# A change to a kernel

A Trainium2 kernel in Tile for eight cores. Each change is traced through the code before it is run; then its result is given, and at the end why.

## The inputs

From the reference program:

~~~python
kernel_name = 'mk_seq_preln_d1_jaxref_r8_2951e1'
_drawn_inputs = setup_float32
def setup_float32(seed: int=0):
    np.random.seed(seed)
    _w = jnp.asarray
    def _L0_attn_setup():
        import jax, jax.numpy as jnp
        import numpy as np
        DIM = 128
        HEADS = 16
        DIM_HEAD = 64
        SCALE = 16.0
        EPS = 1e-05
        def layernorm(x, g):
            mean = jnp.mean(x, axis=-1, keepdims=True)
            var = jnp.var(x, axis=-1, keepdims=True)
            return (x - mean) * jax.lax.rsqrt(var + EPS) * g
        def l2norm(t):
            return t / jnp.maximum(jnp.linalg.norm(t, axis=-1, keepdims=True), 1e-12)
        key = jax.random.key(0)
        ks = jax.random.split(key, 5)
        inner = HEADS * DIM_HEAD
        x = jax.random.normal(ks[0], (2, 256, DIM), dtype=jnp.float32)
        Wq = jax.random.normal(ks[1], (inner, DIM), dtype=jnp.float32) * 0.02
        Wkv = jax.random.normal(ks[2], (2 * DIM_HEAD, DIM), dtype=jnp.float32) * 0.02
        Wout = jax.random.normal(ks[3], (DIM, inner), dtype=jnp.float32) * 0.02
        g1 = jnp.ones((DIM,), dtype=jnp.float32)
        g2 = jnp.ones((DIM,), dtype=jnp.float32)
        return {'x': x, 'g1': g1, 'Wq': Wq, 'Wkv': Wkv, 'Wout': Wout, 'g2': g2}
    _L0_attn_in = _L0_attn_setup()
    def _L0_ffn_setup():
        import jax, jax.numpy as jnp
        import numpy as np
        import math
        N_EXP = 8
        TOP_K = 2
        CAPACITY_FACTOR = 1.25
        def _capacity(num_tokens):
            cap = math.floor(TOP_K * CAPACITY_FACTOR * num_tokens / N_EXP)
            cap += cap % 2
            return int(cap)
        key = jax.random.key(0)
        k1, k2, k3, k4 = jax.random.split(key, 4)
        B, C, d = (4, 128, 128)
        x = jax.random.normal(k1, (B, C, d), dtype=jnp.float32)
        w_g = jax.random.normal(k2, (d, N_EXP), dtype=jnp.float32) * 0.02
        c_fc = jax.random.normal(k3, (N_EXP, d, 4 * d), dtype=jnp.float32) * 0.02
        c_proj = jax.random.normal(k4, (N_EXP, 4 * d, d), dtype=jnp.float32) * 0.02
        return {'x': x, 'w_g': w_g, 'c_fc': c_fc, 'c_proj': c_proj}
    _L0_ffn_in = _L0_ffn_setup()
    _d = {'L0_attn_x': _L0_attn_in['x'], 'L0_attn_g1': _L0_attn_in['g1'], 'L0_attn_Wq': _L0_attn_in['Wq'], 'L0_attn_Wkv': _L0_attn_in['Wkv'], 'L0_attn_Wout': _L0_attn_in['Wout'], 'L0_attn_g2': _L0_attn_in['g2'], 'L0_ffn_w_g': _L0_ffn_in['w_g'], 'L0_ffn_c_fc': _L0_ffn_in['c_fc'], 'L0_ffn_c_proj': _L0_ffn_in['c_proj']}
    _x0 = _d['L0_attn_x']
    _d['L0_attn_x'] = jax.random.normal(jax.random.fold_in(jax.random.key(0), 1), (8, 512, 128), dtype=_x0.dtype)
    del _x0
    return _d
def setup_float32(seed=0):
    import zlib
    import numpy as np
    out = dict(_drawn_inputs(seed))
    spreads = {'L0_attn_g1': (1.0, 0.2), 'L0_attn_g2': (1.0, 0.2)}
    factors = {}
    for name, (base, spread) in spreads.items():
        noise = np.random.default_rng([zlib.crc32(name.encode()), seed]).standard_normal(out[name].shape)
        drawn = base * np.exp(spread * noise) if base else spread * noise
        out[name] = jnp.asarray(drawn.astype(out[name].dtype))
    for name, factor in factors.items():
        out[name] = (out[name] * factor).astype(out[name].dtype)
    return out
def setup_inputs():
    return {k: jnp.asarray(v).astype(jnp.bfloat16) for k, v in setup_float32(0).items()}
~~~

## The kernel

This version passes the check below. Lines that stand in the diff are not repeated here, as marked.

~~~python
import numpy as np
import ml_dtypes
from concourse import mybir
# ... lines 4 to 33 stand in the diff
    pid = nc.sync.partition_id()
# ... lines 35 to 289 stand in the diff
~~~

## The check

Each version is built for the chip and then run in the instruction-level simulator with its race detector on. The run must end, and the outputs must be finite and agree with the reference within bounds. A version can fail by a data race, a semaphore race, a deadlock, NaN or inf, wrong values, a read of memory that it has not written, or a refusal by the build. The simulator fills memory that was never written with NaN and refuses most reads of bytes that still belong to an earlier tile. Tile gives a tile its slot at its first write; tiles of one tag take their slots in the order in which the code first writes them, while other ready work may be reordered; a deadlock over slots is found when the kernel is built. The race detector takes semaphore waits and drains, with what follows from them, as order. Queue order serves between TensorE's matmuls and transposes, except in the row-tile case below; on another engine it does not order a compute instruction's write after an earlier compute instruction's read, whatever the distance. It also counts as data races, when nothing orders them, two engines on one PSUM bank and 32-partition quadrant, reads included; two matmuls from different row tiles of one tiling mode into one bank and quadrant; and two Pool instructions in which different Q7 cores both read or both write the same 16 partitions, the cores being counted from each operand's start partition. A wait on an engine's compute instruction covers its earlier compute instructions. Most reads of SBUF or PSUM bytes last written under another tensor's name are refused, padding included.

## Change 1, to the kernel above

~~~diff
--- before.py
+++ after.py
@@ -4,30 +4,39 @@
 import concourse.bass as bass
 BF = mybir.dt.bfloat16
 F32 = mybir.dt.float32
+I32 = mybir.dt.int32
+U32 = mybir.dt.uint32
 AF = mybir.ActivationFunctionType
 OP = mybir.AluOpType
 AX = mybir.AxisListType
 EPS = 1e-5
 CAP = 1280.0
 G8 = [list(range(8))]
+S32 = float(2.0 ** 32)
+LN2 = float(np.log(2.0))
+ORDER = (3, 2, 1, 0)
 def input_shard_spec():
     return {"L0_attn_x": (("core_a", "core_b", "hbm"), None, None)}
-def _consts():
+def _sel():
+    sel = np.zeros((32, 8, 128))
+    for h in range(16):
+        for k in (h, 16 + h):
+            sel[k, h // 2, (h % 2) * 64:(h % 2) * 64 + 64] = 1
+    return sel.reshape(32, 1024).astype(ml_dtypes.bfloat16)
+def _ctab():
     p = np.arange(128)
     ident = np.eye(128)
     tri = (p[None, :] >= p[:, None]).astype(np.float32)
     ones = np.ones((128, 128))
+    bd = (p[:, None] // 64 == p[None, :] // 64).astype(np.float32)
     bo = (p[:, None] // 64 == np.arange(2)[None, :]).astype(np.float32)
-    sel = np.zeros((128, 8, 128))
-    for h in range(16):
-        sel[h, h // 2, (h % 2) * 64:(h % 2) * 64 + 64] = 1
-        sel[16 + h, h // 2, (h % 2) * 64:(h % 2) * 64 + 64] = 1
-    return np.concatenate([ident, tri, ones, sel.reshape(128, 1024), bo], 1).astype(ml_dtypes.bfloat16)
+    return np.concatenate([ident, tri, ones, bd, bo], 1).astype(ml_dtypes.bfloat16)
 def kernel(tc, ins, outs):
     nc = tc.nc
     x = ins["L0_attn_x"]
     out = outs[0]
-    ctab = nc.inline_tensor(_consts(), name="ctab")
+    ctab = nc.inline_tensor(_ctab(), name="ctab")
+    seltab = nc.inline_tensor(_sel(), name="seltab")
     c = np.arange(8)
     lt = np.repeat((c[None, :] < c[:, None]).astype(np.float32)[:, :, None], 128, 2)
     lttab = nc.inline_tensor(lt, name="lttab")
@@ -35,255 +44,415 @@
     with (
         tc.sbuf_pool(name="cst", bufs=1) as cst,
         tc.sbuf_pool(name="wrk", bufs=2) as wrk,
-        tc.psum_pool(name="ps2", bufs=2) as ps2,
-        tc.psum_pool(name="ps1", bufs=4) as ps1,
+        tc.psum_pool(name="pss", bufs=2) as pss,
+        tc.psum_pool(name="psv", bufs=1) as psv,
+        tc.psum_pool(name="psm", bufs=2) as psm,
+        tc.manual_schedule(),
     ):
-        xs = cst.tile([128, 4, 128], BF, name="xs")
-        nc.sync.dma_start(out=xs[:], in_=x[0].rearrange("(b p) d -> p b d", p=128))
-        C = cst.tile([128, 1410], BF, name="C")
-        nc.scalar.dma_start(out=C[:], in_=ctab[:, :])
-        wq = cst.tile([128, 8, 128], BF, name="wq")
-        nc.sync.dma_start(out=wq[:], in_=ins["L0_attn_Wq"][:, :].rearrange("(c p) d -> p c d", p=128))
-        wkv = cst.tile([128, 128], BF, name="wkv")
-        nc.scalar.dma_start(out=wkv[:], in_=ins["L0_attn_Wkv"][:, :])
-        g1 = cst.tile([128, 1], BF, name="g1")
-        nc.gpsimd.dma_start(out=g1[:], in_=ins["L0_attn_g1"][:].unsqueeze(1))
-        wo = cst.tile([128, 1024], BF, name="wo")
-        nc.gpsimd.dma_start(out=wo[:], in_=ins["L0_attn_Wout"][:, :])
-        g2 = cst.tile([128, 128], BF, name="g2")
-        nc.gpsimd.dma_start(out=g2[:], in_=ins["L0_attn_g2"][:].partition_broadcast(128))
-        wg = cst.tile([128, 8], BF, name="wg")
-        nc.gpsimd.dma_start(out=wg[:], in_=ins["L0_ffn_w_g"][:, :])
-        L0 = cst.tile([8, 128], F32, name="L0")
-        nc.sync.dma_start(out=L0[:], in_=lttab[bass.ds(pid, 1)].rearrange("a c m -> (a c) m"))
-        fc = cst.tile([128, 8, 512], BF, name="fc")
-        nc.sync.dma_start(out=fc[:], in_=ins["L0_ffn_c_fc"][:, :, :].rearrange("e d f -> d e f"))
-        pj = cst.tile([128, 8, 4, 128], BF, name="pj")
-        nc.sync.dma_start(out=pj[:], in_=ins["L0_ffn_c_proj"][:, :, :].rearrange("e (p c) d -> p e c d", c=4))
-        nc.scalar.preload_act_table_set("natural_log_exp_and_others")
-        ident = C[:, 0:128]
-        tri = C[:, 128:256]
-        ones = C[:, 256:384]
-        sel = C[0:32, 384:1408].rearrange("p (a b) -> p a b", a=8)
-        bo = C[:, 1408:1410]
-        ones8 = cst.tile([8, 128], F32, name="ones8")
-        nc.vector.memset(ones8[:], 1.0)
-        g1f = cst.tile([128, 1], F32, name="g1f")
-        nc.vector.tensor_copy(g1f[:], g1[:])
-        def bank(shape, dt, name):
-            return ps1.tile(shape, dt, name=name, tag="b1")
-        wqT = cst.tile([128, 8, 128], BF, name="wqT")
-        woT = cst.tile([128, 8, 128], BF, name="woT")
-        kvT = cst.tile([128, 128], BF, name="kvT")
-        for src, dst in ((lambda i: wq[:, i, :], wqT), (lambda i: wo[:, i * 128:(i + 1) * 128], woT)):
-            t = bank([128, 8, 128], BF, "wt")
-            for i in range(8):
-                nc.tensor.transpose(t[:, i, :], src(i), ident)
-            nc.vector.tensor_copy(dst[:], t[:])
-        t = bank([128, 128], BF, "wt2")
-        nc.tensor.transpose(t[:], wkv[:], ident)
-        nc.vector.tensor_copy(kvT[:], t[:])
-        def ln_stats(src, blks, name, fold):
-            st = wrk.tile([128, blks, 6], F32, name=name + "s")
-            mv = wrk.tile([128, blks, 2], F32, name=name + "m")
-            for b in range(blks):
-                nc.vector.bn_stats(st[:, b, :], src(b))
-                nc.vector.bn_aggr(mv[:, b, :], st[:, b, :])
-            r = wrk.tile([128, blks], F32, name=name + "r")
-            if fold:
-                nc.vector.tensor_scalar(r[:], mv[:, :, 1], 1.0 + EPS, EPS * EPS, OP.mult, OP.add)
-            else:
-                nc.vector.tensor_scalar(r[:], mv[:, :, 1], EPS, None, OP.add)
-            nc.scalar.activation(r[:], r[:], AF.Ln)
-            nc.scalar.activation(r[:], r[:], AF.Exp, scale=-0.5)
-            return mv, r
-        mv, r = ln_stats(lambda b: xs[:, b, :], 4, "l0", True)
-        xn = wrk.tile([128, 4, 128], BF, name="xn")
-        for b in range(4):
-            nc.vector.tensor_scalar(xn[:, b, :], xs[:, b, :], mv[:, b, 0:1], r[:, b:b + 1], OP.subtract, OP.mult)
-        t = bank([128, 4, 128], BF, "xnt")
-        for b in range(4):
-            nc.tensor.transpose(t[:, b, :], xn[:, b, :], ident)
-        xnT = cst.tile([128, 4, 128], BF, name="xnT")
-        nc.vector.tensor_scalar(xnT[:], t[:], g1f[:], None, OP.mult)
-        kp = bank([128, 4, 128], F32, "kp")
-        for b in range(4):
-            nc.tensor.matmul(kp[:, b, :], lhsT=xnT[:, b, :], rhs=kvT[:], start=True, stop=True)
-        va = cst.tile([128, 4, 65], BF, name="va")
-        nc.vector.memset(va[:, :, 64:65], 1.0)
-        nc.vector.tensor_copy(va[:, :, 0:64], kp[:, :, 64:128])
-        ks = wrk.tile([128, 4, 64], F32, name="ks")
-        nc.scalar.activation(ks[:], kp[:, :, 0:64], AF.Square)
-        kss = wrk.tile([128, 4], F32, name="kss")
-        nc.vector.tensor_reduce(kss[:], ks[:], AX.X, OP.add)
-        S32 = float(2.0 ** 32)
-        bq = cst.tile([128, 2], F32, name="bq")
-        nc.vector.memset(bq[:, 0:1], 16.0 * float(np.log(2.0)))
-        nc.vector.memset(bq[:, 1:2], 20.0 * float(np.log(2.0)))
-        def rnorm(dst, src, pre, bcol):
-            nc.vector.tensor_scalar(dst, src, pre, 1e-24, OP.mult, OP.max)
-            nc.scalar.activation(dst, dst, AF.Ln, scale=S32)
-            nc.scalar.activation(dst, dst, AF.Exp, scale=-0.5, bias=bq[:, bcol:bcol + 1])
-        kr = wrk.tile([128, 4], F32, name="kr")
-        rnorm(kr[:], kss[:], 1.0, 0)
-        kn = wrk.tile([128, 4, 2, 64], BF, name="kn")
-        for b in range(4):
-            for u in range(2):
-                nc.vector.tensor_scalar(kn[:, b, u, :], kp[:, b, 0:64], kr[:, b:b + 1], None, OP.mult)
-        t = bank([128, 4, 128], BF, "knt")
-        for b in range(4):
-            nc.tensor.transpose(t[:, b, :], kn[:, b].rearrange("p a d -> p (a d)"), ident)
-        kT = cst.tile([128, 4, 128], BF, name="kT")
-        nc.vector.tensor_copy(kT[:], t[:])
-        x1 = cst.tile([128, 4, 128], F32, name="x1")
-        x2T = cst.tile([128, 4, 128], BF, name="x2T")
-        lg = cst.tile([128, 4, 8], F32, name="lg")
-        for i in (3, 2, 1, 0):
-            qT = wrk.tile([128, 8, 128], BF, name="qT")
-            sq = wrk.tile([128, 8, 128], BF, name="sq")
-            for g in range(2):
-                qp = bank([128, 4, 128], F32, "qp")
-                for u in range(4):
-                    nc.tensor.matmul(qp[:, u, :], lhsT=wqT[:, 4 * g + u, :], rhs=xnT[:, i, :], start=True, stop=True)
-                nc.scalar.activation(sq[:, 4 * g:4 * g + 4, :], qp[:], AF.Square)
-                nc.vector.tensor_copy(qT[:, 4 * g:4 * g + 4, :], qp[:])
-            ss = bank([128, 16], F32, "ss")
-            for u in range(8):
-                nc.tensor.matmul(ss[:, 2 * u:2 * u + 2], lhsT=sq[:, u, :], rhs=bo, start=True, stop=True)
-            rq = wrk.tile([128, 16], F32, name="rq")
-            rnorm(rq[:], ss[:], 256.0, 1)
-            rr = wrk.tile([128, 32], BF, name="rr")
-            nc.vector.tensor_copy(rr[:, 0:16], rq[:])
-            nc.vector.tensor_tensor(rr[:, 16:32], rq[:], rr[:, 0:16], OP.subtract)
-            t = bank([32, 128], BF, "rrt")
-            nc.tensor.transpose(t[:], rr[:], ident)
-            rT = wrk.tile([32, 128], BF, name="rT")
-            nc.vector.tensor_copy(rT[:], t[:])
-            qn = wrk.tile([128, 8, 128], BF, name="qn")
-            for g in range(2):
-                rb = bank([128, 4, 128], F32, "rb")
-                for u in range(4):
-                    nc.tensor.matmul(rb[:, u, :], lhsT=sel[:, 4 * g + u, :], rhs=rT[:], start=True, stop=True)
-                nc.vector.tensor_tensor(qn[:, 4 * g:4 * g + 4, :], qT[:, 4 * g:4 * g + 4, :], rb[:], OP.mult)
-            pT = wrk.tile([128, 4, 2, 2, 4, 128], BF, name="pT")
-            for j in range(i + 1):
-                for g in range(2):
-                    s = ps2.tile([128, 2, 512], F32, name="s", tag="s")
-                    for par in range(2):
-                        lo = 64 * par
-                        nc.tensor.matmul(
-                            s[:, par, :], lhsT=kT[lo:lo + 64, j, :],
-                            rhs=qn[lo:lo + 64, 4 * g:4 * g + 4, :].rearrange("p a t -> p (a t)"),
-                            start=True, stop=True)
-                    nc.scalar.activation(pT[:, j, g].rearrange("p a b t -> p (a b t)"),
-                                         s[:].rearrange("p a n -> p (a n)"), AF.Exp, scale=16.0)
-                    if j == i:
-                        nc.gpsimd.affine_select(
-                            out=pT[:, j, g].rearrange("p a b t -> p (a b) t"),
-                            in_=pT[:, j, g].rearrange("p a b t -> p (a b) t"),
-                            pattern=[[0, 8], [1, 128]], compare_op=OP.is_ge, fill=0.0,
-                            base=0, channel_multiplier=-1)
-            on = wrk.tile([128, 16, 64], BF, name="on")
-            for h0, nh in ((0, 6), (6, 6), (12, 4)):
-                pv = bank([128, 6, 65], F32, "pv")
-                for h in range(h0, h0 + nh):
-                    pr, par = h // 2, h % 2
-                    for j in range(i + 1):
-                        nc.tensor.matmul(pv[:, h - h0, :], lhsT=pT[:, j, pr // 4, par, pr % 4, :],
-                                         rhs=va[:, j, :], start=(j == 0), stop=(j == i))
-                rz = wrk.tile([128, 6, 1], F32, name="rz")
-                nc.vector.reciprocal(rz[:, 0:nh, :], pv[:, 0:nh, 64:65])
-                nc.vector.tensor_tensor(on[:, h0:h0 + nh, :], pv[:, 0:nh, 0:64],
-                                        rz[:, 0:nh, :].to_broadcast([128, nh, 64]), OP.mult)
-            t = bank([128, 8, 128], BF, "ont")
-            onf = on[:].rearrange("p h d -> p (h d)")
-            for u in range(8):
-                nc.tensor.transpose(t[:, u, :], onf[:, u * 128:(u + 1) * 128], ident)
-            oT = wrk.tile([128, 8, 128], BF, name="oT")
-            nc.vector.tensor_copy(oT[:], t[:])
-            ao = bank([128, 128], F32, "ao")
-            for u in range(8):
-                nc.tensor.matmul(ao[:], lhsT=oT[:, u, :], rhs=woT[:, u, :], start=(u == 0), stop=(u == 7))
-            mv, r = ln_stats(lambda b: ao[:], 1, "l1", False)
-            tt = wrk.tile([128, 128], F32, name="tt")
-            nc.vector.scalar_tensor_tensor(tt[:], ao[:], mv[:, 0, 0:1], g2[:], OP.subtract, OP.mult)
-            nc.vector.scalar_tensor_tensor(x1[:, i, :], tt[:], r[:, 0:1], xs[:, i, :], OP.mult, OP.add)
-            mv, r = ln_stats(lambda b: x1[:, i, :], 1, "l2", False)
-            x2 = wrk.tile([128, 128], BF, name="x2")
-            nc.vector.tensor_scalar(x2[:], x1[:, i, :], mv[:, 0, 0:1], r[:, 0:1], OP.subtract, OP.mult)
-            t = bank([128, 128], BF, "x2t")
-            nc.tensor.transpose(t[:], x2[:], ident)
-            nc.vector.tensor_copy(x2T[:, i, :], t[:])
-            t = bank([128, 8], F32, "lgp")
-            nc.tensor.matmul(t[:], lhsT=x2T[:, i, :], rhs=wg[:], start=True, stop=True)
-            nc.vector.tensor_copy(lg[:, i, :], t[:])
-        m8 = cst.tile([128, 4, 8], F32, name="m8")
-        mk = cst.tile([128, 4, 2, 8], BF, name="mk")
-        for b in range(4):
-            nc.vector.max(m8[:, b, :], lg[:, b, :])
-            for k in range(2):
-                nc.vector.tensor_scalar(mk[:, b, k, :], lg[:, b, :], m8[:, b, k:k + 1], None, OP.is_equal)
-        pr2 = cst.tile([128, 4, 2], F32, name="pr2")
-        e2 = wrk.tile([128, 4], F32, name="e2")
-        nc.vector.tensor_tensor(e2[:], m8[:, :, 1], m8[:, :, 0], OP.subtract)
-        nc.scalar.activation(e2[:], e2[:], AF.Exp)
-        den = wrk.tile([128, 4], F32, name="den")
-        nc.vector.tensor_scalar(den[:], e2[:], 1.0, None, OP.add)
-        nc.vector.reciprocal(pr2[:, :, 0], den[:])
-        nc.vector.tensor_tensor(pr2[:, :, 1], e2[:], pr2[:, :, 0], OP.mult)
+        call = cst.tile([8, 16], F32, name="call")
+        every = [cst.tile([128, 8, 128], BF, name=f"every{b}") for b in range(4)]
+        _body(tc, nc, ins, x, out, ctab, seltab, lttab, pid, cst, wrk, pss, psv, psm, call, every)
+def _body(tc, nc, ins, x, out, ctab, seltab, lttab, pid, cst, wrk, pss, psv, psm, call, every):
+    V, S, P, T, Y = nc.vector, nc.scalar, nc.gpsimd, nc.tensor, nc.sync
+    def bank(shape, dt, name):
+        return psm.tile(shape, dt, name=name, tag="m")
+    xs = cst.tile([128, 4, 128], BF, name="xs")
+    xv = x[0].rearrange("(b p) d -> p b d", p=128)
+    Y.dma_start(out=xs[:, 3, :], in_=xv[:, 3, :])
+    wq = cst.tile([128, 8, 128], BF, name="wq")
+    S.dma_start(out=wq[:], in_=ins["L0_attn_Wq"][:, :].rearrange("(p i) d -> p i d", i=8))
+    Y.dma_start(out=xs[:, 0:3, :], in_=xv[:, 0:3, :])
+    C = cst.tile([128, 514], BF, name="C")
+    S.dma_start(out=C[:], in_=ctab[:, :])
+    wkv = cst.tile([128, 128], BF, name="wkv")
+    Y.dma_start(out=wkv[:], in_=ins["L0_attn_Wkv"][:, :])
+    g1 = cst.tile([128, 1], BF, name="g1")
+    S.dma_start(out=g1[:], in_=ins["L0_attn_g1"][:].unsqueeze(1))
+    S.preload_act_table_set("natural_log_exp_and_others")
+    sel_t = cst.tile([32, 8, 128], BF, name="sel")
+    Y.dma_start(out=sel_t[:].rearrange("p a b -> p (a b)"), in_=seltab[:, :])
+    wo = cst.tile([128, 1024], BF, name="wo")
+    Y.dma_start(out=wo[:], in_=ins["L0_attn_Wout"][:, :])
+    g2 = cst.tile([128, 128], BF, name="g2")
+    Y.dma_start(out=g2[:], in_=ins["L0_attn_g2"][:].partition_broadcast(128))
+    wg = cst.tile([128, 8], BF, name="wg")
+    Y.dma_start(out=wg[:], in_=ins["L0_ffn_w_g"][:, :])
+    L0 = cst.tile([8, 128], F32, name="L0")
+    Y.dma_start(out=L0[:], in_=lttab[bass.ds(pid, 1)].rearrange("a c m -> (a c) m"))
+    fc = cst.tile([128, 8, 512], BF, name="fc")
+    Y.dma_start(out=fc[:], in_=ins["L0_ffn_c_fc"][:, :, :].rearrange("e d f -> d e f"))
+    pj = cst.tile([128, 8, 4, 128], BF, name="pj")
+    Y.dma_start(out=pj[:], in_=ins["L0_ffn_c_proj"][:, :, :].rearrange("e (p c) d -> p e c d", c=4))
+    ident = C[:, 0:128]
+    tri = C[:, 128:256]
+    ones = C[:, 256:384]
+    bd = C[:, 384:512]
+    bo = C[:, 512:514]
+    ones8 = cst.tile([8, 128], F32, name="ones8")
+    V.memset(ones8[:], 1.0)
+    bq = cst.tile([128, 3], F32, name="bq")
+    V.memset(bq[:, 0:1], 16.0 * LN2)
+    V.memset(bq[:, 1:2], 20.0 * LN2)
+    V.memset(bq[:, 2:3], float(2.0 ** -63))
+    va = cst.tile([128, 4, 65], BF, name="va")
+    V.memset(va[:, :, 64:65], 1.0)
+    io8 = cst.tile([128, 8], F32, name="io8")
+    P.iota(io8[:], pattern=[[1, 8]], base=0, channel_multiplier=0, allow_small_or_imprecise_dtypes=True)
+    st = cst.tile([128, 4, 6], F32, name="st")
+    mv = cst.tile([128, 4, 2], F32, name="mv")
+    rs = cst.tile([128, 4], F32, name="rs")
+    xn = cst.tile([128, 4, 128], BF, name="xn")
+    xnT = cst.tile([128, 4, 128], BF, name="xnT")
+    wqT = cst.tile([128, 8, 128], BF, name="wqT")
+    kvT = cst.tile([128, 128], BF, name="kvT")
+    woT = cst.tile([128, 8, 128], BF, name="woT")
+    def lnstat(b0, b1):
+        for b in range(b0, b1):
+            V.bn_stats(st[:, b, :], xs[:, b, :])
+        for b in range(b0, b1):
+            V.bn_aggr(mv[:, b, :], st[:, b, :])
+        r = rs[:, b0:b1]
+        V.tensor_scalar(r, mv[:, b0:b1, 1], 1.0 + EPS, EPS * EPS, OP.mult, OP.add)
+        S.activation(r, r, AF.Ln)
+        S.activation(r, r, AF.Exp, scale=-0.5)
+    def center(b):
+        V.tensor_scalar(xn[:, b, :], xs[:, b, :], mv[:, b, 0:1], rs[:, b:b + 1], OP.subtract, OP.mult)
+    lnstat(3, 4)
+    g1f = cst.tile([128, 1], F32, name="g1f")
+    V.tensor_copy(g1f[:], g1[:])
+    t = bank([128, 8, 128], BF, "wqt")
+    for i in range(8):
+        T.transpose(t[:, i, :], wq[:, i, :], ident)
+    tk = bank([128, 128], BF, "wkt")
+    T.transpose(tk[:], wkv[:], ident)
+    V.tensor_scalar(wqT[:].rearrange("d u (r i e) -> d (u r) i e", r=2, i=8),
+                    t[:].rearrange("d i (h e) -> d h i e", h=16), g1f[:], None, OP.mult)
+    center(3)
+    t = bank([128, 128], BF, "xt3")
+    T.transpose(t[:], xn[:, 3, :], ident)
+    V.tensor_copy(xnT[:, 3, :], t[:])
+    V.tensor_scalar(kvT[:, 0:64].rearrange("d (i e) -> d i e", i=8),
+                    tk[:, 0:64].rearrange("d (e i) -> d i e", i=8), g1f[:], None, OP.mult)
+    V.tensor_scalar(kvT[:, 64:128], tk[:, 64:128], g1f[:], None, OP.mult)
+    qn = [cst.tile([128, 8, 128], BF, name=f"qn{i}") for i in range(4)]
+    qps = pss.tile([128, 2, 512], F32, name="q3", tag="s")
+    sbs = pss.tile([128, 2, 512], F32, name="b3", tag="s")
+    sq3 = wrk.tile([128, 2, 512], BF, name="sq3")
+    r3 = cst.tile([128, 2, 512], F32, name="r3")
+    for g in range(2):
+        for u in range(4):
+            T.matmul(qps[:, g, u * 128:(u + 1) * 128], lhsT=wqT[:, 4 * g + u, :], rhs=xnT[:, 3, :], start=True, stop=True)
+    for g in range(2):
+        S.activation(sq3[:, g, :], qps[:, g, :], AF.Square)
+        T.matmul(sbs[:, g, :], lhsT=bd, rhs=sq3[:, g, :], start=True, stop=True)
+    lnstat(0, 3)
+    for b in range(3):
+        center(b)
+    t = bank([128, 3, 128], BF, "xt")
+    for b in range(3):
+        T.transpose(t[:, b, :], xn[:, b, :], ident)
+    V.tensor_copy(xnT[:, 0:3, :], t[:])
+    kp = bank([128, 4, 128], F32, "kp")
+    for b in range(4):
+        T.matmul(kp[:, b, :], lhsT=xnT[:, b, :], rhs=kvT[:], start=True, stop=True)
+    ks = cst.tile([128, 4, 64], F32, name="ks")
+    kr = cst.tile([128, 4, 1], F32, name="kr")
+    for g in range(2):
+        S.activation(r3[:, g, :], sbs[:, g, :], AF.Ln, scale=256.0 * S32, bias=bq[:, 2:3])
+        S.activation(r3[:, g, :], r3[:, g, :], AF.Exp, scale=-0.5, bias=bq[:, 1:2])
+        if g == 0:
+            S.activation(ks[:], kp[:, :, 0:64], AF.Square)
+            V.tensor_reduce(kr[:, :, 0], ks[:], AX.X, OP.add)
+            V.tensor_scalar(kr[:, :, 0], kr[:, :, 0], 1e-24, None, OP.max)
+            S.activation(kr[:, :, 0], kr[:, :, 0], AF.Ln, scale=S32)
+            S.activation(kr[:, :, 0], kr[:, :, 0], AF.Exp, scale=-0.5, bias=bq[:, 0:1])
+    kn = cst.tile([128, 4, 2, 64], BF, name="kn")
+    V.scalar_tensor_tensor(qn[3][:, 0:4, :].rearrange("p a t -> p (a t)"), r3[:, 0, :], 16e12, qps[:, 0, :], OP.min, OP.mult)
+    V.tensor_tensor(kn[:], kp[:, :, 0:64].unsqueeze(2).to_broadcast([128, 4, 2, 64]),
+                    kr[:].unsqueeze(2).to_broadcast([128, 4, 2, 64]), OP.mult)
+    tkn = bank([128, 4, 128], BF, "tkn")
+    kT = cst.tile([128, 4, 128], BF, name="kT")
+    for b in (3, 2, 1, 0):
+        T.transpose(tkn[:, b, :], kn[:, b].rearrange("p a d -> p (a d)"), ident)
+    V.tensor_copy(kT[:], tkn[:])
+    V.scalar_tensor_tensor(qn[3][:, 4:8, :].rearrange("p a t -> p (a t)"), r3[:, 1, :], 16e12, qps[:, 1, :], OP.min, OP.mult)
+    V.tensor_copy(va[:, :, 0:64], kp[:, :, 64:128])
+    x1 = cst.tile([128, 4, 128], F32, name="x1")
+    x2T = cst.tile([128, 4, 128], BF, name="x2T")
+    m8 = cst.tile([128, 4, 8], F32, name="m8")
+    mk = cst.tile([128, 4, 2, 8], BF, name="mk")
+    pT = {}
+    on = {}
+    def wout_prep():
+        t = bank([128, 8, 128], BF, "wot")
+        for i in range(8):
+            T.transpose(t[:, i, :], wo[:, i * 128:(i + 1) * 128], ident)
+        V.tensor_copy(woT[:], t[:])
+        yield
+    def qprep(i):
+        qT = wrk.tile([128, 8, 128], BF, name="qT")
+        sq = wrk.tile([128, 8, 128], BF, name="sq")
+        for g in range(2):
+            qp = bank([128, 4, 128], F32, "qp")
+            for u in range(4):
+                T.matmul(qp[:, u, :], lhsT=wqT[:, 4 * g + u, :], rhs=xnT[:, i, :], start=True, stop=True)
+            a = slice(4 * g, 4 * g + 4)
+            V.tensor_copy(qT[:, a, :], qp[:])
+            P.tensor_tensor(sq[:, a, :], qT[:, a, :], qT[:, a, :], OP.mult)
+            yield
+        yield
+        ss = bank([128, 16], F32, "ss")
+        for u in range(8):
+            T.matmul(ss[:, 2 * u:2 * u + 2], lhsT=sq[:, u, :], rhs=bo, start=True, stop=True)
+        rq = wrk.tile([128, 16], F32, name="rq")
+        V.tensor_scalar(rq[:], ss[:], 256.0, 1e-24, OP.mult, OP.max)
+        S.activation(rq[:], rq[:], AF.Ln, scale=S32)
+        S.activation(rq[:], rq[:], AF.Exp, scale=-0.5, bias=bq[:, 1:2])
+        rr = wrk.tile([128, 32], BF, name="rr")
+        yield
+        V.tensor_copy(rr[:, 0:16], rq[:])
+        V.tensor_tensor(rr[:, 16:32], rq[:], rr[:, 0:16], OP.subtract)
+        yield
+        t = bank([32, 128], BF, "rrt")
+        T.transpose(t[:], rr[:], ident)
+        rT = wrk.tile([32, 128], BF, name="rT")
+        V.tensor_copy(rT[:], t[:])
+        yield
+        for g in range(2):
+            rb = bank([128, 4, 128], F32, "rb")
+            for u in range(4):
+                T.matmul(rb[:, u, :], lhsT=sel_t[:, 4 * g + u, :], rhs=rT[:], start=True, stop=True)
+            V.tensor_tensor(qn[i][:, 4 * g:4 * g + 4, :], qT[:, 4 * g:4 * g + 4, :], rb[:], OP.mult)
+            yield
+    def pvgroup(i, g):
+        pv = psv.tile([128, 2, 512], F32, name="pv", tag="v")
+        js = list(range(i - 1, -1, -1)) + [i]
+        for hh in range(8):
+            u, par = hh // 2, hh % 2
+            o = pv[:, hh // 4, (hh % 4) * 65:(hh % 4) * 65 + 65]
+            for n, j in enumerate(js):
+                T.matmul(o, lhsT=pT[i, g, j][:, par, u, :], rhs=va[:, j, :], start=(n == 0), stop=(n == i))
+            if hh % 4 == 3 and hh < 7:
+                yield
+        pvv = pv[:, :, 0:260].rearrange("p a (h c) -> p a h c", c=65)
+        rz = wrk.tile([128, 2, 4, 1], F32, name="rz")
+        V.reciprocal(rz[:], pvv[:, :, :, 64:65])
+        V.tensor_tensor(on[i][:, 8 * g:8 * g + 8, :].rearrange("p (a h) d -> p a h d", a=2),
+                        pvv[:, :, :, 0:64], rz[:].to_broadcast([128, 2, 4, 64]), OP.mult)
+        yield
+    def rstd(name, var, newton):
+        v = wrk.tile([128, 1], F32, name=name)
+        V.tensor_scalar(v[:], var, EPS, None, OP.add)
+        r = wrk.tile([128, 1], F32, name=name + "r")
+        if not newton:
+            S.activation(r[:], v[:], AF.Ln)
+            S.activation(r[:], r[:], AF.Exp, scale=-0.5)
+            return r
+        V.tensor_scalar(r[:].bitcast(I32), v[:].bitcast(I32), 1, None, OP.logical_shift_right)
+        V.tensor_scalar(r[:].bitcast(I32), r[:].bitcast(I32), -1.0, float(0x5f3759df), OP.mult, OP.add)
+        a = wrk.tile([128, 1], F32, name=name + "a")
+        for _ in range(3):
+            V.scalar_tensor_tensor(a[:], r[:], r[:], v[:], OP.mult, OP.mult)
+            V.tensor_scalar(a[:], a[:], -0.5, 1.5, OP.mult, OP.add)
+            V.tensor_tensor(r[:], r[:], a[:], OP.mult)
+        return r
+    def tail(i, newton):
+        t = bank([128, 8, 128], BF, "ont")
+        onf = on[i][:].rearrange("p h d -> p (h d)")
+        for u in range(8):
+            T.transpose(t[:, u, :], onf[:, u * 128:(u + 1) * 128], ident)
+        oT = wrk.tile([128, 8, 128], BF, name="oT")
+        V.tensor_copy(oT[:], t[:])
+        yield
+        ao = bank([128, 128], F32, "ao")
+        for u in range(8):
+            T.matmul(ao[:], lhsT=oT[:, u, :], rhs=woT[:, u, :], start=(u == 0), stop=(u == 7))
+        s6 = wrk.tile([128, 6], F32, name="s6")
+        m2 = wrk.tile([128, 2], F32, name="m2")
+        V.bn_stats(s6[:], ao[:])
+        V.bn_aggr(m2[:], s6[:])
+        tt = wrk.tile([128, 128], F32, name="tt")
+        V.scalar_tensor_tensor(tt[:], ao[:], m2[:, 0:1], g2[:], OP.subtract, OP.mult)
+        r = rstd("va1", m2[:, 1:2], newton)
+        yield
+        V.scalar_tensor_tensor(x1[:, i, :], tt[:], r[:, 0:1], xs[:, i, :], OP.mult, OP.add)
+        s6 = wrk.tile([128, 6], F32, name="s6")
+        m2 = wrk.tile([128, 2], F32, name="m2")
+        V.bn_stats(s6[:], x1[:, i, :])
+        V.bn_aggr(m2[:], s6[:])
+        r = rstd("va2", m2[:, 1:2], newton)
+        yield
+        x2 = wrk.tile([128, 128], BF, name="x2")
+        V.tensor_scalar(x2[:], x1[:, i, :], m2[:, 0:1], r[:, 0:1], OP.subtract, OP.mult)
+        yield
+        t = bank([128, 128], BF, "x2t")
+        T.transpose(t[:], x2[:], ident)
+        V.tensor_copy(x2T[:, i, :], t[:])
+        yield
+        t = bank([128, 8], F32, "lgp")
+        T.matmul(t[:], lhsT=x2T[:, i, :], rhs=wg[:], start=True, stop=True)
+        lg = wrk.tile([128, 8], F32, name="lg")
+        V.tensor_copy(lg[:], t[:])
+        ix = wrk.tile([128, 8], U32, name="ix")
+        V.max_with_indices(m8[:, i, :], ix[:], lg[:])
+        ixf = wrk.tile([128, 2, 1], F32, name="ixf")
+        V.tensor_copy(ixf[:, :, 0], ix[:, 0:2])
+        V.tensor_tensor(mk[:, i], io8[:].unsqueeze(1).to_broadcast([128, 2, 8]),
+                        ixf[:].to_broadcast([128, 2, 8]), OP.is_equal)
+        yield
+    wt = cst.tile([128, 4, 8], F32, name="wt")
+    def routing():
         rk = bank([128, 5, 16], F32, "rk")
-        for b in range(5):
+        for b in (4, 0, 1, 2, 3):
             last = min(b, 3)
             for bb in range(last + 1):
-                nc.tensor.matmul(rk[:, b, :], lhsT=tri if bb == b else ones,
-                                 rhs=mk[:, bb].rearrange("p k e -> p (k e)"), start=(bb == 0), stop=(bb == last))
+                T.matmul(rk[:, b, :], lhsT=tri if bb == b else ones,
+                         rhs=mk[:, bb].rearrange("p k e -> p (k e)"), start=(bb == 0), stop=(bb == last))
         cnt = cst.tile([1, 16], F32, name="cnt")
-        nc.vector.tensor_copy(cnt[:], rk[0:1, 4, :])
+        V.tensor_copy(cnt[:], rk[0:1, 4, :])
         rks = cst.tile([128, 4, 16], F32, name="rks")
-        nc.vector.tensor_copy(rks[:], rk[:, 0:4, :])
-        call = cst.tile([8, 16], F32, name="call")
+        V.tensor_copy(rks[:], rk[:, 0:4, :])
         with tc.collective(replica_groups=G8, shared_outs=[call[:]], sems=1) as cc:
             (recv,) = cc.sems
             inc = cc.remote_dma_broadcast_einops(call[:], cnt[:], remote_sem=recv, repeat="R p f -> S (R p) f")
             cc.wait_inc(recv, inc, acquire=[call[:]])
+        pr2 = cst.tile([128, 4, 2], F32, name="pr2")
+        dv = wrk.tile([128, 4], F32, name="dv")
+        V.tensor_tensor(dv[:], m8[:, :, 0], m8[:, :, 1], OP.subtract)
+        S.activation(dv[:], dv[:], AF.Tanh, scale=0.5)
+        V.tensor_scalar(pr2[:, :, 0], dv[:], 0.5, 0.5, OP.mult, OP.add)
+        V.tensor_scalar(pr2[:, :, 1], dv[:], -0.5, 0.5, OP.mult, OP.add)
+        yield
+        yield
         bs = bank([128, 16], F32, "bs")
-        nc.tensor.matmul(bs[:], lhsT=L0[:], rhs=call[:], start=True, stop=False)
-        nc.tensor.matmul(bs[:, 8:16], lhsT=ones8[:], rhs=call[:, 0:8], start=False, stop=True)
+        T.matmul(bs[:], lhsT=L0[:], rhs=call[:], start=True, stop=False)
+        T.matmul(bs[:, 8:16], lhsT=ones8[:], rhs=call[:, 0:8], start=False, stop=True)
         thr = wrk.tile([128, 1, 16], F32, name="thr")
-        nc.vector.tensor_scalar(thr[:, 0, :], bs[:], -1.0, CAP, OP.mult, OP.add)
+        V.tensor_scalar(thr[:, 0, :], bs[:], -1.0, CAP, OP.mult, OP.add)
         kpm = wrk.tile([128, 4, 16], F32, name="kpm")
-        nc.vector.tensor_tensor(kpm[:], rks[:], thr[:].to_broadcast([128, 4, 16]), OP.is_le)
-        nc.vector.tensor_tensor(kpm[:], kpm[:], mk[:].rearrange("p b k e -> p b (k e)"), OP.mult)
-        wt = cst.tile([128, 4, 8], F32, name="wt")
+        V.tensor_tensor(kpm[:], rks[:], thr[:].to_broadcast([128, 4, 16]), OP.is_le)
+        V.tensor_tensor(kpm[:], kpm[:], mk[:].rearrange("p b k e -> p b (k e)"), OP.mult)
         w1 = wrk.tile([128, 4, 2, 8], F32, name="w1")
-        nc.vector.tensor_tensor(w1[:], kpm[:].rearrange("p b (k e) -> p b k e", k=2),
-                                pr2[:].unsqueeze(3).to_broadcast([128, 4, 2, 8]), OP.mult)
-        nc.vector.tensor_tensor(wt[:], w1[:, :, 0, :], w1[:, :, 1, :], OP.add)
-        ob = cst.tile([128, 4, 128], BF, name="ob")
-        x2f = x2T[:].rearrange("p b t -> p (b t)")
-        fcv = fc[:].rearrange("d e (f c) -> d e c f", c=4)
-        for e in range(8):
-            hT = wrk.tile([128, 4, 512], BF, name="hT")
-            for g in range(2):
-                s = ps2.tile([128, 2, 512], F32, name="h", tag="s")
-                for u in range(2):
-                    nc.tensor.matmul(s[:, u, :], lhsT=fcv[:, e, 2 * g + u, :], rhs=x2f, start=True, stop=True)
-                nc.scalar.activation(hT[:, 2 * g:2 * g + 2, :], s[:], AF.Gelu)
-            y = bank([128, 4, 128], F32, "y")
-            for b in range(4):
-                for u in range(4):
-                    nc.tensor.matmul(y[:, b, :], lhsT=hT[:, u, b * 128:(b + 1) * 128], rhs=pj[:, e, u, :],
-                                     start=(u == 0), stop=(u == 3))
-            for b in range(4):
-                dst = ob if e == 7 else x1
-                nc.vector.scalar_tensor_tensor(dst[:, b, :], y[:, b, :], wt[:, b, e:e + 1], x1[:, b, :], OP.mult, OP.add)
-        every = cst.tile([128, 8, 512], BF, name="every")
-        with tc.collective(replica_groups=G8, shared_outs=[every[:]], sems=1) as cc:
+        V.tensor_tensor(w1[:], kpm[:].rearrange("p b (k e) -> p b k e", k=2),
+                        pr2[:].unsqueeze(3).to_broadcast([128, 4, 2, 8]), OP.mult)
+        V.tensor_tensor(wt[:], w1[:, :, 0, :], w1[:, :, 1, :], OP.add)
+        yield
+    units = []
+    for i in ORDER:
+        on[i] = cst.tile([128, 16, 64], BF, name=f"on{i}")
+        for g in range(2):
+            for j in [i] + list(range(i - 1, -1, -1)):
+                units.append((i, g, j))
+    tasks = []
+    def step(n=1):
+        for _ in range(n):
+            for task in list(tasks):
+                try:
+                    next(task)
+                except StopIteration:
+                    tasks.remove(task)
+    def scores(un):
+        i, g, j = un
+        s = pss.tile([128, 2, 512], F32, name="s", tag="s")
+        for par in range(2):
+            lo = 64 * par
+            T.matmul(s[:, par, :], lhsT=kT[lo:lo + 64, j, :],
+                     rhs=qn[i][lo:lo + 64, 4 * g:4 * g + 4, :].rearrange("p a t -> p (a t)"), start=True, stop=True)
+        return s
+    def chain(*gens):
+        for gg in gens:
+            yield from gg
+    sp = scores(units[0])
+    qtask = {2: qprep(2)}
+    tasks.append(qtask[2])
+    step(2)
+    tasks.append(wout_prep())
+    for n, (i, g, j) in enumerate(units):
+        s = sp
+        if n + 1 < len(units):
+            qt = qtask.pop(units[n + 1][0], None) if units[n + 1][0] != i else None
+            if qt is not None:
+                for _ in qt:
+                    pass
+            sp = scores(units[n + 1])
+        pt = cst.tile([128, 2, 4, 128], BF, name=f"pT{i}{g}{j}")
+        pT[i, g, j] = pt
+        S.activation(pt[:].rearrange("p a b t -> p (a b t)"), s[:].rearrange("p a n -> p (a n)"), AF.Exp, scale=16.0)
+        if j == i:
+            v = pt[:].rearrange("p a b t -> p (a b) t")
+            P.affine_select(out=v, in_=v, pattern=[[0, 8], [1, 128]], compare_op=OP.is_ge, fill=0.0,
+                            base=0, channel_multiplier=-1)
+        step()
+        if j == 0 or i == 0:
+            if g == 0:
+                tasks.append(pvgroup(i, 0))
+            else:
+                tasks.append(chain(pvgroup(i, 1), tail(i, i < 2)))
+        if n in (5, 9):
+            qt = qprep(1 if n == 5 else 0)
+            tasks.append(qt)
+            qtask[1 if n == 5 else 0] = qt
+    fcv = fc[:].rearrange("d e (f c) -> d e c f", c=4)
+    hT = {}
+    def hidden(b, ep):
+        s = pss.tile([128, 2, 512], F32, name="h", tag="s")
+        for k in range(2):
+            for u in range(4):
+                T.matmul(s[:, k, u * 128:(u + 1) * 128], lhsT=fcv[:, 2 * ep + k, u, :], rhs=x2T[:, b, :], start=True, stop=True)
+        return s
+    def gelu(b, ep, s):
+        h = cst.tile([128, 2, 4, 128], BF, name=f"hT{b}{ep}")
+        hT[b, ep] = h
+        S.activation(h[:].rearrange("p a c t -> p (a c t)"), s[:].rearrange("p a n -> p (a n)"), AF.Gelu)
+    ob = cst.tile([128, 4, 128], BF, name="ob")
+    def combine(b, ep):
+        h = hT[b, ep]
+        y = bank([128, 2, 128], F32, "y")
+        for k in range(2):
+            for u in range(4):
+                T.matmul(y[:, k, :], lhsT=h[:, k, u, :], rhs=pj[:, 2 * ep + k, u, :], start=(u == 0), stop=(u == 3))
+        for k in range(2):
+            e = 2 * ep + k
+            dst = ob if e == 7 else x1
+            V.scalar_tensor_tensor(dst[:, b, :], y[:, k, :], wt[:, b, e:e + 1], x1[:, b, :], OP.mult, OP.add)
+    def store(b):
+        with tc.collective(replica_groups=G8, shared_outs=[every[b][:]], sems=1) as cc:
             (recv,) = cc.sems
-            obf = ob[:].rearrange("p b d -> p (b d)")
-            inc = cc.remote_dma_broadcast_einops(every[:], obf, remote_sem=recv, repeat="R p f -> S p R f")
-            cc.wait_inc(recv, inc, acquire=[every[:]])
-        for r in range(8):
-            eng = nc.sync if r % 2 else nc.scalar
-            eng.dma_start(out=out[r].rearrange("(b p) d -> p b d", p=128),
-                          in_=every[:, r, :].rearrange("p (b d) -> p b d", b=4))
+            inc = cc.remote_dma_broadcast_einops(every[b][:], ob[:, b, :], remote_sem=recv, repeat="R p f -> S p R f")
+            cc.wait_inc(recv, inc, acquire=[every[b][:]])
+        for h in range(2):
+            Y.dma_start(out=out[4 * h:4 * h + 4, b * 128:(b + 1) * 128, :].rearrange("r p d -> p r d"),
+                        in_=every[b][:, 4 * h:4 * h + 4, :])
+    fun = [(b, ep) for b in ORDER for ep in range(4)]
+    done = [0]
+    def advance(limit):
+        while done[0] < limit:
+            b, ep = fun[done[0]]
+            combine(b, ep)
+            done[0] += 1
+            if ep == 3:
+                store(b)
+            return
+    tail0 = tasks
+    hp = hidden(*fun[0])
+    routed = False
+    for n, (b, ep) in enumerate(fun):
+        s = hp
+        gelu(b, ep, s)
+        step()
+        if n + 1 < len(fun):
+            if fun[n + 1][0] < 2:
+                while tasks:
+                    step()
+            hp = hidden(*fun[n + 1])
+        if not tasks:
+            if not routed:
+                tasks.append(routing())
+                routed = True
+            else:
+                for _ in range(2):
+                    advance(n)
+    while tasks:
+        step()
+    while done[0] < 16:
+        advance(16)
~~~

### Trace

1. The hunks in order.
 - Header and tables: I32, U32, `ORDER`; `sel` becomes a separate [32,1024] table; `ctab` shrinks to 514 columns and gains `bd`.
 - Pools: `pss` (2 bufs), `psv` (1), `psm` (2), plus `tc.manual_schedule()`. `call` and four `every{b}` tiles are made first.
 - Loads: moved to the sync and scalar queues; `wq` is loaded as `(p i) d`.
 - Prologue: g1 is folded into `wqT` and `kvT`; block 3's queries are normalised through `bd`.
 - Attention: generators `qprep`, `pvgroup`, `tail`, `wout_prep` advanced by `step()`.
 - Routing: `max_with_indices`, Tanh, a count exchange.
 - Experts: `hidden`, `gelu`, `combine`, and four `store` collectives.

2. PSUM space. `pss` tiles are [128,2,512] F32, 4 KiB each, 2 bufs: 4 banks. `psv` has 2 banks and `psm` 2 × 1. The total is exactly the 8 banks that the Trainium skill's PSUM page gives. SBUF: `pT` 20 × 2048, `hT` 16 × 2048, `qn`, `on` and `every` 8192 each, `fc` and `pj` 8192 each, the rest of `cst` about 29 KB, `wrk` about 21 KB. That is near 165 KB, well below about 208 KiB.

3. Head layout. `wq[p,i]` is Wq row 8p+i. With p = 8h+e the row is 64h+8e+i, and `d i (h e) -> d h i e` puts it at position 8i+e of head h. For K, `tk[:, 0:64].rearrange("d (e i) -> d i e", i=8)` puts dim 8e+i at position 8i+e. Q and K share one permutation, so dot products agree; V is copied unpermuted. `g1f` is per partition d, the model dimension, in both weights, so dropping it from `xnT` is equivalent.

4. Block 3 normalisation. `bd` sums squares over each 64-partition half and spreads the sum to that half. Ln of 2^40·ss + 2^-63, then Exp with -0.5 and 20·ln2, gives 2^-20·2^20·ss^-0.5 = ss^-0.5. The cap 16e12 equals 1/sqrt(1e-24/256), the floor of `qprep`. `scalar_tensor_tensor` has one PSUM input, `qps`; `r3` is SBUF. Legal.

5. `psm` slots in written order: `wqt`, `wkt`, `xt3`, `xt`, `kp`, `tkn`. Does `xt3` wait on a read that comes after it? `wqt` is last read by the `wqT` write, issued before `xt3`. `wkt` is read later, but its slot is next wanted by `kp`, after both `kvT` writes. `tkn` takes the slot of `xt`, read into `xnT` by then; `kp` is read last by the `va` copy, before the first `qp`. In every generator each bank tile (`wot`, `qp`, `ss`, `rrt`, `rb`, `ont`, `ao`, `x2t`, `lgp`, `rk`, `bs`) is written and last read between two yields, and `y` is written and last read within one `combine`. No slot cycle.

6. `pss`: `qps` and `sbs` hold both slots; their last reads precede `scores(units[0])`. In iteration n, `scores(units[n + 1])` is issued before the Exp of s(n), so it wants the slot of s(n-1), whose Exp was issued one trip earlier. In the expert loop `gelu` precedes `hidden(n+1)`. Closed.

7. `psv` has one slot and `pv` lives across a yield, so could two groups interleave? Units: i=3 is n=0..7, i=2 is 8..13, i=1 is 14..17, i=0 is 18 and 19. `pvgroup(1,0)` is appended at 15 and runs at 16 and 17. `chain(pvgroup(1,1),…)` is appended at 17 and writes its first half at 18. `pvgroup(0,0)` is appended at 18. At 19 the list runs the chain first (second half and reads), then `pvgroup(0,0)` first half. At f0 (first expert trip) `pvgroup(0,0)` finishes before `pvgroup(0,1)` starts. The list order saves it.

8. Are `qn` values ready? `qprep` has eight yields. `qprep(2)` takes two steps plus n=0..5. `qprep(1)`, appended at 5, runs at 6..12 and is drained at 13 by `for _ in qt`; `qprep(0)`, appended at 9, is drained at 17. Each precedes its `scores`. `qT` with two slots: `qprep(0)` first writes at 10, after `qprep(2)` ended. Closed.

9. Is each `x2T[:, b]` written before `hidden` reads it? `chain(3)` starts at n=8 and writes at 14. `chain(2)` starts at 14 and writes at f0; `hidden(2,0)` comes at trip 3. For b<2, `while tasks: step()` at trip 7 drains everything first. Routing is then appended and finishes within trip 8 before the first `advance`, so `wt` exists before `combine`. `advance(n)` handles only items below n, whose Gelu has been issued. The final `while done[0] < 16` reaches all 16.

10. `wrk` lifetimes with overlapping tails: tail 1's second `m2` lives f2 to f3, and tail 0's first `m2` is written at f3. At most two are live, and at f3 the list puts tail 1's read first. `va1r`, `va2r` and `tt` live one step. No cycle.

11. Attention order. `js` ends with the diagonal and has i+1 entries, so `stop=(n == i)` is the last. Head 8g+hh = 2(4g+u)+par matches `pt` layout [par,u]. The four groups of a bank are opened one after another, so a later first_mm clears bits only of finished groups. The two row tiles in `scores` write separate banks `s[:, 0]` and `s[:, 1]`. `sel_t` (K=32) and `L0` (K=8) matmuls enter banks whose former tile was read by VectorE first, and Tile waits on that read. Closed.

12. Operands. GpSimd gets `iota`, SBUF `tensor_tensor` and `affine_select`, all from partition 0, so no core crossing and no PSUM. The shift `logical_shift_right` runs alone on I32; the next op, in fp32, rounds 0x5f3759df arithmetic by about 64 to 128 units, about 1e-5 relative, and three Newton steps remove it. `max_with_indices` takes 8 values; indices below 8 are exact in F32. Its argument order is a builder matter; max, index, input fits the shapes and dtypes.

13. Routing values. Tanh(d/2)·0.5+0.5 is the two-way softmax. Tanh sits between Gelus; the ScalarE page says a load is put before every activation that needs one, so at most time is lost.

14. Collectives. Five now, each with its own `cc.sems` and own destination `call` or `every{b}`, never otherwise written. Could a fast core's write land on bytes in use? These are `bufs=1` named tiles with no earlier owner. The stores read `every[b]` after `acquire`. Whether semaphores are recycled between collectives is inside the builder; the printed lines show no sharing. `ob[:, b, :]` is complete at ep==3, because e=7 writes it then, and other blocks write other columns.

15. Weighing: slots, order and values all close. The riskiest access is the single `pv` slot shared by overlapping groups, closed by `for task in list(tasks)` running the older task first. Residual doubt lies in the back-to-back collectives and builder signatures. The forecast is a pass.

Verdict before the run: it passes the check (chance of passing: 77 in 100).

### Result

The version passed the check.

## Why change 1 passed

A near version read memory that it had not written, or went out of bounds:

~~~text
concourse.bass_interp.WorkerFailure: Worker process crashed during simulation: 1 (exit code 1), 2 (exit code 1), 3 (exit code 1), 4 (exit code 1), 5 (exit code 1), 6 (exit code 1), 7 (exit code 1), 8 (exit code 1)
Worker 1 raised RuntimeError: Attempt to read data for sbuf tensor qn2_189 (id: 38) accessed memory that's uninitialized
(The other workers' errors are in this exception's `raised`, and on stderr.)
~~~

From that version to this one:

~~~diff
--- before.py
+++ after.py
@@ -364,8 +364,15 @@
             yield from gg
     sp = scores(units[0])
-    tasks.append(chain(wout_prep(), qprep(2)))
+    qtask = {2: qprep(2)}
+    tasks.append(qtask[2])
+    step(2)
+    tasks.append(wout_prep())
     for n, (i, g, j) in enumerate(units):
         s = sp
         if n + 1 < len(units):
+            qt = qtask.pop(units[n + 1][0], None) if units[n + 1][0] != i else None
+            if qt is not None:
+                for _ in qt:
+                    pass
             sp = scores(units[n + 1])
         pt = cst.tile([128, 2, 4, 128], BF, name=f"pT{i}{g}{j}")
@@ -382,6 +389,8 @@
             else:
                 tasks.append(chain(pvgroup(i, 1), tail(i, i < 2)))
-                if i >= 2:
-                    tasks.append(qprep(i - 2))
+        if n in (5, 9):
+            qt = qprep(1 if n == 5 else 0)
+            tasks.append(qt)
+            qtask[1 if n == 5 else 0] = qt
     fcv = fc[:].rearrange("d e (f c) -> d e c f", c=4)
     hT = {}
~~~

The easiest break was a consumer traced before its producer. `qprep` is a generator whose `qn[i]` halves are written on its 7th and 8th advances, while `scores(units[n + 1])` runs before that trip's `step()`. A read traced before the write has nothing to wait on: Tile derives dependencies from the code's order.

In the near version `chain(wout_prep(), qprep(2))` spends n=0 on `wout_prep`, so `qprep(2)` gets six advances, at n=1 to 6. At n=7 `scores(units[8])` reads `qn[2]` with neither half written. That fits the message naming `qn2_189`: the halves are written at n=7 and n=8, after that trip's `scores`, and every later `scores` on `qn[2]` reads a half already written, so by count only this call reads it unwritten. By count `qprep(1)` (five advances before n=13) and `qprep(0)` (three before n=17) were late too; the run stopped at `qn2`, so these are not run.

Here `step(2)` plus n=0 to 5 gives eight advances, so `qn[2]` is complete by n=5. `qprep(1)` gets seven before n=13 and `qprep(0)` seven before n=17; `for _ in qt` runs the eighth before `scores`. The rule that decides comes from the code's order, and the message confirms it.

On a chip. No chip run of this version is shown, and a pass in the simulator leaves that open.

The trace in hindsight. The forecast was right. Step 8 decided it: eight yields, two steps plus n=0 to 5 for block 2, drains at 13 and 17, all matching the code on recount. Steps 7 and 9 also recount correctly, for the `pv` slot and for `x2T` before `hidden`. Step 15 ranked the `pv` slot as riskiest, whereas the near version's run shows the `qn` order failing. Step 12 left the argument order of `max_with_indices` and step 14 the collectives' semaphores to the builder; the pass settles both for this check only.

To carry over. When producers become generators advanced by a step loop, count the advances each has had before the first line that reads its output, including tasks chained ahead of it and whether the read precedes that trip's step.
